# A change to a kernel

A Trainium2 kernel in raw Bass. Each change is traced through the code before it is run; then its result is given, and at the end why.

## The inputs

From the reference program:

~~~python
kernel_name = 'mk_recurrent_d1_jaxref_r8_3e0b0f'
~~~

The reference program's inputs, by name, type and shape:

~~~text
L0_attn_x: float32 [8, 512, 128]
L0_attn_Wq: float32 [128, 128]
L0_attn_Wk: float32 [128, 128]
L0_attn_Wv: float32 [128, 128]
L0_attn_Wo: float32 [128, 128]
L0_attn_compressibility: float32 [16, 1, 1]
L0_attn_phase_threshold: float32 [16, 1, 1]
L0_ffn_norm1_w: float32 [128]
L0_ffn_norm2_w: float32 [128]
L0_ffn_wq: float32 [128, 128]
L0_ffn_wk: float32 [128, 128]
L0_ffn_wv: float32 [128, 128]
L0_ffn_wo: float32 [128, 128]
L0_ffn_router_w: float32 [128, 8]
L0_ffn_sh_gate: float32 [128, 256]
L0_ffn_sh_up: float32 [128, 256]
L0_ffn_sh_down: float32 [256, 128]
L0_ffn_e_gate: float32 [8, 128, 256]
L0_ffn_e_up: float32 [8, 128, 256]
L0_ffn_e_down: float32 [8, 256, 128]
~~~

## The kernel

This version passes the check below. Parts that the changes do not touch are left out, as marked.

~~~python
import concourse.bass as bass
from concourse import mybir
from contextlib import ExitStack
B, L, D = 8, 512, 128
H, HD = 16, 8
E, F = 8, 256
NE = E + 1
NT = L // 128
NG = H // 4
VW = 12
NFH = F // 128
PAIRS = [(0, 2), (0, 0), (0, 1), (1, 0), (1, 1), (2, 0)]
COPIES = {"Q": (slice(0, 3), slice(3, 5), slice(5, 6)), "K": (slice(1, 6, 2), slice(2, 5, 2), slice(0, 1))}
HP = H // 2
HALF = 64
ROW_ADD = HD * len(PAIRS)
RUNS = {"X": (0, 2), "W": (2, 4), "Y": (4, 6), "Z": (6, 8)}
PADDED = 4
MASKED = -10000.0
NEVER = -1e30
STAGE1 = [(g, "all", [j]) for g in range(NG) for j in range(NT)]
STAGE2 = [(g, kind, js) for g in range(NG) for kind, js in (("first", [0]), ("second", [1]), ("rest", [3, 2]))]
ATTENTION = STAGE1 + STAGE2
N1, UNITS = len(STAGE1), len(ATTENTION)
SLOTS = 4
def width(n):
    _g, kind, js = ATTENTION[n]
    return L if kind == "all" else sum(L - 128 * j for j in js)
# ... lines 29 to 38 stand in the diff
spread(MAX["Z"], {5: 3, 6: 4, 7: 4, 8: 5})
PLACES[3].insert(2, "outT")
PLACES[5].insert(2, "maxT_Y")
PLACES[9] += ["maxT_Z"]
PLACES[16] += ["hT", "xnT"]
PLACES[17] += ["Q2"]
PLACES[18] += ["K2"]
PLACES[19] += ["V2", ("oT2", 0)]
PLACES[20] += [("oT2", 1), ("oT2", 2)]
PLACES[21] += [("oT2", 3)]
PLACES[22] += ["ctxT2"]
PLACES[23] += ["proj2"]
PLACES[25] += ["Q1"]
PLACES[26] += ["h2T"]
PLACES[27] += ["logits", "K1"]
PLACES[EXPERT] += ["suffix"]
PLACES[EXPERT + 1] += [("oT1", 0), "combT", ("oT1", 1)]
PLACES[EXPERT + 3] += [("oT1", 2), ("oT1", 3)]
spread(MAX["X"], {EXPERT + e: n for e, n in enumerate((0, 0, 5, 4, 4, 3))})
spread(MAX["W"], {EXPERT + 5 + e: n for e, n in enumerate((2, 6, 6, 2))})
PLACES[EXPERT + 4].insert(2, "V1")
PLACES[EXPERT + 4].insert(4, "ctxT1")
# ... lines 61 to 84 stand in the diff
        self.total = [(len(self.order) + 1) // 2, len(self.order) // 2]
        self.before = before
    def __call__(self, name):
        n = self.at[name]
        return n % 2, self.before[n % 2] + n // 2
    def row(self, it):
        later = Uses.__new__(Uses)
# ... lines 92 to 99 stand in the diff
O_USES = (2 * NG // 2 + 1, 2 * NG // 2)
WEIGHED = 2 * len(STAGE2)
DOWNS = NE + 1
DEPTH = 3
SPLIT_STEPS = 8
STORED = 3 * 2 * 16
def program(nc, x, par, n1w, n2w, w1, w2, router, w_gu, w_dn, out):
    dt, ALU, ACT, AX = mybir.dt, mybir.AluOpType, mybir.ActivationFunctionType, mybir.AxisListType
    fp32, fp32r, bf16 = dt.float32, dt.float32r, dt.bfloat16
    ctx_ = ExitStack()
    with ctx_:
        def sb(name, shape, t=fp32):
            return ctx_.enter_context(nc.sbuf_tensor(name, shape, t))
        def sem(name):
            return ctx_.enter_context(nc.semaphore(name))
# ... lines 115 to 156 left out
        count = {run: 2 * (p1 - p0) * NT for run, (p0, p1) in RUNS.items()}
        mh = {run: sb("mh" + run, [128, 2, n], bf16) for run, n in count.items()}
        mT = {run: sb("mT" + run, [2 * n, 128], bf16) for run, n in count.items()}
# ... lines 160 to 198 left out
        S = [pb("S0", 1024), pb("S1", 1024)]
# ... lines 200 to 202 left out
        m_full, m_read = [sem("m_full0"), sem("m_full1")], [sem("m_read0"), sem("m_read1")]
# ... lines 204 to 214 left out
        max_ready = {run: sem("max_ready" + run) for run in RUNS}
# ... lines 216 to 218 left out
        row_in = {run: sem("row_in" + run) for run in RUNS}
# ... lines 220 to 237 left out
        def read(u, name):
            k, n = u(name)
            return m_read[k], n + 2
# ... lines 241 to 243 left out
        def wait_apart(engine, semaphore, value):
            engine.wait_ge(semaphore, value)
            engine.sem_inc(passed, 1)
# ... lines 247 to 250 left out
        def store_part(engine, name, i, part):
            at = COPIES[name[0]][part]
            copies = len(range(*at.indices(len(PAIRS))))
            for r in range(2):
                engine.dma_start(scratch[name][r, at].rearrange("c p n -> p c n"),
                                 parts[i % 2][HALF * r:HALF * r + HALF, part:part + 1, :].broadcast_to([HALF, copies, L]))\
                    .then_inc(stored[name], 16)
        def load_stack(engine, name, bt):
            engine.wait_ge(stored[name], (bt + 1) * STORED)
            if name == "K2" and (not isinstance(bt, int) or bt > 0):
# ... lines 261 to 267 left out
        def _(sp):
            sp.dma_start(xin[:, :, :], x_t[0]).then_inc(xin_in, 16)
            sp.dma_start(pars[:, :, :], par).then_inc(par_in, 16)
            sp.dma_start(n1s[:, :], n1w).then_inc(n_in, 16)
            sp.dma_start(n2s[:, :], n2w).then_inc(n_in, 16)
            sp.dma_start(rts[:, :], router).then_inc(w_in, 16)
            def restack(name, i, bt):
                sp.wait_ge(parts_ready, bt * 4 + i + 1)
                for part in range(3):
                    store_part(sp, name, i, part)
                load_stack(sp, name, bt)
            def maxima_rows(run):
                per, (p0, p1) = count[run] // 2, RUNS[run]
                for part in range(2):
                    for r in range(2):
                        at, i = HALF * r + ROW_ADD + part, 2 * part + r
                        sp.dma_start(stack["Q2"][at:at + 1, p0:p1, :].rearrange("o h (t n) -> o (h t) n", n=128),
                                     mT[run][i * per:(i + 1) * per, :]).then_inc(row_in[run], 16)
            def prepare(u, bt, it=None):
                if it is None:
                    for i, name in enumerate(("Q2", "K2")):
                        for part, (ready, value) in enumerate((read(u, name), (second_part, i + 1), (parts_ready, i + 1))):
                            wait_apart(sp, ready, value)
                            store_part(sp, name, i, part)
                    for name in ("Q2", "K2"):
                        load_stack(sp, name, bt)
                else:
                    for k in range(2):
                        wait_apart(sp, s_full[k], it * S_USES + N1)
                    restack("Q2", 0, bt)
                    restack("K2", 1, bt)
                    for k in range(2):
                        wait_apart(sp, s_full[k], it * S_USES + UNITS)
# ... lines 301 to 307 stand in the diff
                    for i, name in ((2, "Q1"), (3, "K1")):
                        sp.wait_ge(parts_ready, i + 1)
                        for part in range(3):
                            store_part(sp, name, i, part)
            def spread_weights(u, it):
                wait_apart(sp, *read(u, "combT"))
                sp.dma_start(weights_of, cT[:, :]).then_inc(cb_stored, 16)
                wait_apart(sp, cb_stored, it * 16 + 16)
                for e in range(E):
                    sp.dma_start(CB[:, e, :], weights_of[e:e + 1, :].broadcast_to([128, L])).then_inc(cb_full[e], 16)
            def store(u, it, name):
                wait_apart(sp, *read(u, name))
                sp.dma_start(out_t[bass.ds(it, 1)].rearrange("o p t d -> (o p) t d"), xres[:, :, :]).then_inc(written, 16)
                wait_apart(sp, written, it * 16 + 16)
            def row(u, it, following):
                if following:
                    wait_apart(sp, xn_ready, it + 1)
                    sp.dma_start(xin[:, :, :], x_t[bass.ds(it + 1, 1)].rearrange("o p t d -> (o p) t d")).then_inc(xin_in, 16)
# ... lines 326 to 334 stand in the diff
                if it == 0:
                    sp.wait_ge(setup, 2)
                    for name in ("Q1", "K1"):
                        load_stack(sp, name, 0)
                if following:
                    prepare(u, it + 1, it)
                else:
                    spread_weights(u, it)
                    store(u, it, "outL")
            sp.wait_ge(kset, 4)
            prepare(FIRST, 0)
            for it in range(B):
                row(ROWS[it], it, it < B - 1)
        @block.gpsimd
        def _(pool):
            g = nc.gpsimd
# ... lines 351 to 368 left out
            def split_steps(u, name, bt, following):
                i = ("Q2", "K2", "Q1", "K1").index(name)
                s, p, c = split[i % 2], parts[i % 2], bt * SPLIT_STEPS + 2 * i - 4
                wait_apart(pool, *read(u, name))
# ... lines 373 to 380 left out
            def weigh_expert(it, e):
                k, c = score_use(it, 2 * (EXPERT + e) + 1)
# ... lines 383 to 387 left out
            def row(u, it, following):
# ... lines 389 to 391 left out
                wait_apart(pool, *read(ROWS[it - 1] if it else FIRST, "V1"))
                if it > 0:
                    wait_apart(pool, *full(ROWS[it - 1] if it else FIRST, "suffix"))
# ... lines 395 to 397 left out
                for n in range(N1, UNITS):
                    if following and n == 18:
                        steps = split_steps(u, "Q2", it + 1, True)
                    if following and n == 21:
                        steps = split_steps(u, "K2", it + 1, True)
                    if following and 18 <= n < 24:
                        next(steps)
                for e in range(1, NE - 1):
                    if following and e < 3:
# ... lines 407 to 414 left out
            for name in ("Q1", "K1"):
                for _step in split_steps(FIRST, name, 0, False):
# ... lines 417 to 420 left out
        def _(act):
# ... lines 422 to 432 left out
            def evacuate(u, name, dst, **scale):
                k, _n = u(name)
                act.wait_ge(*full(u, name))
                a.activation(dst, M[k][0:dst.shape[0], 0:dst.shape[-1]], ACT.Identity, **scale).then_inc(m_read[k], 1)
# ... lines 437 to 441 left out
            def projection(u, name, bt):
                i = ("Q2", "K2", "Q1", "K1").index(name)
                k, _n = u(name)
                scale = {"Q2": {"scale": HD ** -0.5}, "Q1": {"scale": qs1[:, :]}}.get(name, {})
                if i >= 2:
                    act.wait_ge(stored[("Q2", "K2")[i - 2]], (bt + 1) * STORED)
                elif not isinstance(bt, int) or bt > 0:
                    act.wait_ge(stored[("Q1", "K1")[i]], bt * STORED)
# ... lines 450 to 452 left out
            def take(u, name, bt):
                if name[:5] == "maxT_":
                    evacuate(u, name, mT[name[5]][:, :])
                elif name == "xnT":
                    evacuate(u, name, xnT[:, :])
                elif name == "hT":
                    evacuate(u, name, hT[:, :], scale=n1s[:, :])
                elif name == "h2T":
                    k, _n = u(name)
                    act.wait_ge(*full(u, name))
                    a.activation(h2T[:, :], M[k][:, :], ACT.Identity, scale=n2s[:, :])
                    a.activation(h2hi[:, :], M[k][:, :], ACT.Identity, scale=n2s[:, :]).then_inc(m_read[k], 1)
                elif name in ("ctxT2", "ctxT1"):
                    evacuate(u, name, ctxT[:, :])
                elif name == "proj1":
                    evacuate(u, name, sT[:, :], scale=0.5)
                elif name in ("V2", "V1"):
                    copy_v(u, name, V2 if name == "V2" else V1)
                elif name in ("Q2", "K2", "Q1", "K1"):
                    projection(u, name, bt)
            def acc_out(it, G):
                k, _c = acc_use(it, G)
                last = NT * G + NT - 1 if G < NG else N1 + 3 * (G - NG) + 2
                act.wait_ge(pv_done, it * UNITS + last + 1 + SLOTS)
                a.activation(OS[:, G % NG, :], O[k][:, :], ACT.Copy).then_inc(o_read[k], 1)
            def weights(it, n, q):
# ... lines 479 to 486 left out
                a.activation(PT[:, n % SLOTS, 2 * q * w:2 * q * w + 2 * w].rearrange("p (r n) -> p r n", r=2),
                             S[k][:, :].rearrange("p (r n) -> p r n", r=2)[:, :, 0:w],
                             ACT.Exp if n < N1 else ACT.Sigmoid).then_inc(s_read[k], 1)
            def row(u, it, following):
                bt = it + 1
                outs = {**{NT * G + NT + (2 if G < NG - 1 else 1): G for G in range(NG)}, **{N1 + 3 * g + 6: NG + g for g in range(NG - 2)},
                        UNITS - 1: 2 * NG - 2}
                for n in range(2, UNITS):
                    names = u.places[n]
                    weights(it, n, 0)
                    for name in names[:len(names) // 2]:
                        take(u, name, bt)
                    weights(it, n, 1)
                    if n == N1 + 6:
# ... lines 501 to 503 left out
                    for name in names[len(names) // 2:]:
                        take(u, name, bt)
                    if n == 24:
                        act.wait_ge(*read(u, "proj2"))
                        for t in range(NT):
                            a.activation(h2t[:, t, :], x1[:, t, :], ACT.Square, accum_out=ssum[:, t:t + 1]).then_inc(squared, 1)
                act.wait_ge(*read(u, "logits"))
                a.activation(lp[:, :, :], ld[:, :, :], ACT.Sigmoid).then_inc(exps_ready, 1)
                a.activation(lq[:, :, :], ld[:, :, :], ACT.Sigmoid, scale=-1.0).then_inc(exps_ready, 1)
                for e in range(NE):
                    k, c = score_use(it, 2 * (EXPERT + e))
# ... lines 515 to 521 left out
                    for name in u.places[EXPERT + e]:
                        take(u, name, bt)
# ... lines 524 to 526 left out
                if following:
                    a.activation(warm[:, :], n1s[:, :], ACT.Exp)
                    for q in range(2):
                        weights(it + 1, 0, q)
                    take(u, "maxT_W", bt)
                    for q in range(2):
                        weights(it + 1, 1, q)
                act.wait_ge(out_scaled, it + 1)
                a.activation(gT[:, :], O[0][:, :], ACT.Tanh, scale=0.5).then_inc(o_read[0], 1)
            tau()
            act.wait_ge(n_in, 32)
            for n in FIRST.places:
                for name in FIRST.places[n]:
                    if name == "Q1":
                        act.wait_ge(tau_step, 5)
                        a.activation(pt[7][:, 0:H], pt[6][:, 0:H], ACT.Sigmoid).then_inc(tau_step, 1)
                        act.wait_ge(scaled, 1)
                    if name == "V2":
                        act.wait_ge(setup, 1)
                    take(FIRST, name, 0)
                    if name == "V2":
                        act.wait_ge(tau_step, 3)
                        a.activation(pt[3][:, :], pt[2][:, :], ACT.Ln).then_inc(tau_step, 1)
                        act.wait_ge(gu_in, 32)
                        for i in range(2):
                            a.activation(wgu_hi[:, :, i * F:i * F + F], gu_raw[i], ACT.Copy).then_inc(gu_hi, 1)
            for n in range(2):
                for q in range(2):
                    weights(0, n, q)
            for it in range(B):
                row(ROWS[it], it, it < B - 1)
        @block.vector
        def _(dve):
            v = nc.vector
            steps = [0]
            def step(ins, apart=False):
                ins.then_inc(dve_step, 1)
                steps[0] += 1
                if apart:
                    wait_apart(dve, dve_step, steps[0])
                else:
                    dve.wait_ge(dve_step, steps[0])
            def norm_stats(bt):
                dve.wait_ge(xin_in, bt * 16 + 16)
                for t in range(NT):
                    last = v.bn_stats(stats[:, t, :], xin[:, t, :])
                step(last, apart=True)
# ... lines 574 to 578 left out
                inverse_root(rinv[:, 0:2, :], root[:, 0:2, :], newton[:, :, :])
            def inverse_root(y, x, t):
                step(v.tensor_scalar(y.bitcast(dt.int32), x.bitcast(dt.int32), 1, None, ALU.logical_shift_right))
                step(v.tensor_scalar(y.bitcast(dt.int32), y.bitcast(dt.int32), -1.0, 1597463007.0, ALU.mult, ALU.add))
                for _i in range(3):
                    step(v.tensor_tensor(t, y, x, ALU.mult))
                    step(v.scalar_tensor_tensor(t, t, -0.5, y, ALU.mult, ALU.mult))
                    step(v.scalar_tensor_tensor(y, t, 1.5, y, ALU.add, ALU.mult))
            def norm_apply(bt):
                for dst, i, ready in ((ht, 1, h_ready), (xn, 0, xn_ready)):
                    for t in range(NT):
                        last = v.tensor_scalar(dst[:, t, :], xin[:, t, :], mv[:, t, 0:1], rinv[:, i, t:t + 1],
                                               ALU.subtract, ALU.mult)
                    last.then_inc(ready, 1)
            def maximum(u, name):
                _m, h, t = name
# ... lines 595 to 602 stand in the diff
                src = nmax[:, :, p0:p1, :].rearrange("p r h t -> p r (h t)")
                hi, lo = (dst[:, part, :].rearrange("p (r n) -> p r n", r=2) for part in range(2))
                step(v.tensor_copy(hi, src))
                v.tensor_tensor(lo, src, hi, ALU.subtract).then_inc(ready, 1)
            def attention_out(u, name, t):
                k, _n = u((name, t))
                w = M[k][:, :].rearrange("p (g q c) -> p (g q) c", g=NG, c=32)
                dve.wait_ge(*full(u, (name, t)))
                if name == "oT1":
                    step(v.tensor_tensor(dsum[:, t, :], w[:, :, HD], dcorr[:, t, :], ALU.add))
                    v.tensor_tensor(corr[:, t, :].rearrange("p (h d) -> p h d", h=H), w[:, :, 0:HD],
                                    corr[:, t, :].rearrange("p (h d) -> p h d", h=H), ALU.add).then_inc(m_read[k], 1)
                    step(v.reciprocal(rden[:, t, :], dsum[:, t, :]))
                    dve.wait_ge(*read(u, (name, t)))
                    v.tensor_tensor(ctxs[:, t, :].rearrange("p (h d) -> p h d", h=H),
# ... lines 618 to 629 left out
            def router(u, it):
# ... lines 631 to 633 left out
                step(v.tensor_reduce(lsum[:, :], lp[:, :, :], AX.X, ALU.add))
# ... lines 635 to 639 left out
                v.tensor_tensor(dtop[:, :], top[:, :, 0], top[:, :, 1], ALU.subtract).then_inc(gap_ready, 1)
                for t in range(NT):
                    last = v.max_index(topi[:, t, :], top[:, t, :], lp[:, t, :])
                step(last)
                step(v.tensor_copy(topf[:, :, :], topi[:, :, :]))
            def combine(it):
                dve.wait_ge(top_ready, it + 1)
                for i, half in ((0, 0.5), (1, -0.5)):
                    last = v.tensor_scalar(wtop[:, i, :], wgap[:, :], half, 0.5, ALU.mult, ALU.add)
                step(last)
                shape = [128, NT, E]
                for i, dst in ((0, lp), (1, lq)):
                    step(v.tensor_tensor(dst[:, :, :], iota_f[:, :].unsqueeze(1).broadcast_to(shape),
                                         topf[:, :, i:i + 1].broadcast_to(shape), ALU.is_equal))
                    step(v.tensor_tensor(dst[:, :, :], dst[:, :, :], wtop[:, i, :].unsqueeze(2).broadcast_to(shape), ALU.mult))
# ... lines 655 to 661 stand in the diff
                        dve.wait_ge(*read(u, "suffix"))
                    attention_out(u, *name)
                elif name == "proj2":
                    dve.wait_ge(*full(u, name))
                    dve.wait_ge(carried, it + 1)
                    v.tensor_tensor(x1[:, :, :].rearrange("p t d -> p (t d)"), M[k][:, :],
                                    x1[:, :, :].rearrange("p t d -> p (t d)"), ALU.add).then_inc(m_read[k], 1)
                elif name == "logits":
                    dve.wait_ge(*full(u, name))
                    lg = M[k][:, 0:NT * E].rearrange("p (t e) -> p t e", t=NT)
                    step(v.tensor_reduce(lmax[:, :], lg, AX.X, ALU.max))
                    v.tensor_tensor(ld[:, :, :], lg, lmax[:, :].unsqueeze(2).broadcast_to([128, NT, E]),
                                    ALU.subtract).then_inc(m_read[k], 1)
                    router(u, it)
                elif name == "suffix":
                    dve.wait_ge(*full(u, name))
                    v.tensor_tensor(corr[:, :, :].rearrange("p t (h d) -> p t h d", h=H),
                                    M[k][:, :].rearrange("p (t h d) -> p t h d", t=NT, h=H),
                                    cneg[:, :].unsqueeze(1).unsqueeze(3).broadcast_to([128, NT, H, HD]),
                                    ALU.mult).then_inc(m_read[k], 1)
                elif name in ("outT", "outL"):
                    dve.wait_ge(*full(u, name))
                    dve.wait_ge(xres_in, it * 16)
                    v.tensor_tensor(xres[:, :, :].rearrange("p t d -> p (t d)"), M[k][:, :],
                                    xres[:, :, :].rearrange("p t d -> p (t d)"), ALU.add).then_inc(m_read[k], 1)
                elif name == "combT":
                    dve.wait_ge(*full(u, name))
                    v.tensor_copy(cT[:, :], M[k][0:E, :]).then_inc(m_read[k], 1)
            def out_by_s(it):
                dve.wait_ge(down_done, (it + 1) * DOWNS + DEPTH)
                dve.wait_ge(*read(ROWS[it], "proj1"))
# ... lines 693 to 696 left out
            last_of = {run: max(n for n, names in PLACES.items() if MAX[run][-1] in names) for run in ("X", "W")}
# ... lines 698 to 701 left out
                step(v.tensor_tensor(bsplit[:, 2, :], pt[5][:, 0:H], bsplit[:, 1, :], ALU.subtract))
                step(v.tensor_tensor(bparts[:, :, :], bparts[:, :, :], bsplit[:, :, :], ALU.mult))
                step(v.tensor_reduce(brow[:, :], bparts[:, :, :].rearrange("p a (h r) -> p h a r", r=2), AX.XY, ALU.add))
                step(v.tensor_scalar(never[:, :], below[:, :], NEVER, None, ALU.mult))
                v.tensor_copy(stack["Q1"][:, :, :], brow[:, :].unsqueeze(2).broadcast_to([128, HP, L])).then_inc(setup, 1)
                dve.wait_ge(counted, 2)
                v.tensor_copy(iota_f[:, :], iota_i[:, :])
                step(v.tensor_copy(rest_f[:, :], rest_i[:, :]))
                dve.wait_ge(tau_step, 6)
                step(v.scalar_tensor_tensor(cneg[:, :], pt[7][:, 0:H], 1.0, pt[7][:, 0:H], ALU.subtract, ALU.mult))
                step(v.tensor_tensor(dcorr[:, :, :], rest_f[:, :].unsqueeze(2).broadcast_to([128, NT, H]),
                                     cneg[:, :].unsqueeze(1).broadcast_to([128, NT, H]), ALU.mult))
                step(v.tensor_scalar(dcorr[:, :, :], dcorr[:, :, :], -2.5e-7, None, ALU.add))
            def row(u, it, following):
                bt = it + 1
# ... lines 717 to 724 stand in the diff
                        out_by_s(it - 1)
                    if n == 1 and it > 0:
# ... lines 727 to 733 stand in the diff
                    norm_apply(bt)
                for n in range(N1, UNITS):
                    weigh(it, n, 0)
                    for name in u.places[n]:
                        if name != "logits":
                            take(u, it, name)
                    if n == 24:
                        dve.wait_ge(squared, (it + 1) * NT)
                        step(v.tensor_scalar(root[:, 2, :], ssum[:, :], 1.0 / D, 1e-6, ALU.mult, ALU.add))
                        inverse_root(rinv[:, 2, :], root[:, 2, :], newton[:, 0, :])
                        for t in range(NT):
                            last = v.tensor_scalar(h2t[:, t, :], x1[:, t, :], rinv[:, 2, t:t + 1], None, ALU.mult)
                        last.then_inc(h2_ready, 1)
                    if n == 26:
                        dve.wait_ge(*read(u, "h2T"))
                        v.tensor_tensor(h2lo[:, :], h2T[:, :], h2hi[:, :], ALU.subtract).then_inc(h2r_ready, 1)
                    weigh(it, n, 1)
                take(u, it, "logits")
                for e in range(NE):
                    work = u.places[EXPERT + e]
                    early = len(work) * 4 // 6 if e > 1 else 2
                    if e > 0:
                        for name in work[:early]:
                            take(u, it, name)
                    k, c = score_use(it, 2 * (EXPERT + e))
                    k2, c2 = score_use(it, 2 * (EXPERT + e) + 1)
                    dve.wait_ge(s_read[k], c + 2)
                    dve.wait_ge(s_full[k2], c2 + 1)
                    v.tensor_tensor(AB[e % DEPTH], AB[e % DEPTH], S[k2][:, :], ALU.mult).then_inc(s_read[k2], 1)
                    if e == 0:
                        take(u, it, "suffix")
                        combine(it)
                    if e > 0:
                        for name in work[early:]:
# ... lines 768 to 774 stand in the diff
                                AB[(NE - 1) % DEPTH].rearrange("p (f n) -> p f n", f=NFH),
                                CB[:, E - 1, :].unsqueeze(1).broadcast_to([128, NFH, L]), ALU.mult).then_inc(routed_last, 1)
                if not following:
                    out_by_s(it)
                    out_gated(it)
                    take(u, it + 1, "outL")
            for k in range(2):
                dve.sem_inc(m_read[k], 1)
                dve.sem_inc(s_read[k], 1)
            norm_stats(0)
            norm_apply(0)
            dve.wait_ge(tau_step, 2)
            v.tensor_scalar(pt[2][:, :], pt[1][:, :], 1.0, None, ALU.add).then_inc(tau_step, 1)
            v.memset(V2[:, :, :, :], 0.0)
            step(v.memset(V1[:, :, :, :], 0.0))
            v.memset(V2[:, :, :, HD:HD + 1], 1.0)
            v.memset(V1[:, :, :, HD:HD + 1], 1.0).then_inc(setup, 1)
            for i, name in enumerate(("Q2", "K2")):
                s, p = split[i], parts[i]
                dve.wait_ge(*read(FIRST, name))
# ... lines 795 to 799 left out
            step(v.tensor_scalar(pt[4][:, :], pt[2][:, :], -1.0, None, ALU.add))
            step(v.tensor_scalar(pt[5][:, :], pt[4][:, :], 0.0, None, ALU.is_equal))
            step(v.tensor_tensor(pt[6][:, :], pt[4][:, :], pt[5][:, :], ALU.add))
            step(v.reciprocal(pt[6][:, :], pt[6][:, :]))
            step(v.tensor_tensor(pt[6][:, :], pt[6][:, :], pt[3][:, :], ALU.mult))
            step(v.tensor_tensor(pt[6][:, :], pt[6][:, :], pt[5][:, :], ALU.add))
            step(v.tensor_tensor(pt[6][:, :], pt[6][:, :], pt[1][:, :], ALU.mult))
            step(v.scalar_tensor_tensor(pt[6][:, :], pars[:, 0, :], 0.0, pt[6][:, :], ALU.max, ALU.add))
            step(v.tensor_scalar(pt[6][:, :], pt[6][:, :], 1e-6, None, ALU.add))
            step(v.reciprocal(pt[5][:, :], pt[6][:, :]))
            step(v.tensor_scalar(pt[3][:, :], pt[5][:, :], 2.0, None, ALU.mult))
            v.tensor_scalar(qs1[:, :], pt[3][:, H:H + 1], HD ** -0.5, None, ALU.mult).then_inc(scaled, 1)
            step(v.scalar_tensor_tensor(pt[4][:, :], pars[:, 1, :], -1.0, pt[3][:, :], ALU.mult, ALU.mult))
            v.scalar_tensor_tensor(pt[6][:, :], pt[3][:, :], MASKED, pt[4][:, :], ALU.mult, ALU.add).then_inc(tau_step, 1)
            for k in range(2):
                v.memset(O[k][:, :], 0.0).then_inc(o_read[k], 1)
            dve.wait_ge(shaped, 4)
            step(v.tensor_copy(identb[:, :], ident[:, :]))
# ... lines 818 to 826 stand in the diff
        def _(pe):
            t_ = nc.tensor
            order, current = [], [None]
            def begin(u, name):
                if u is not current[0]:
                    assert current[0] is None or order == current[0].order
                    order.clear()
                    current[0] = u
                order.append(name)
                assert u.order[len(order) - 1] == name, (name, u.order[len(order) - 1])
                k, _n = u(name)
                pe.wait_ge(*free(u, name))
                return k
            def transposed(u, name, src):
                k = begin(u, name)
                for t in range(NT):
# ... lines 843 to 852 left out
            def maximum(u, name):
                k = begin(u, name)
                _m, h, t = name
                a, hp = HALF * (h % 2), h // 2
                if u is not FIRST and (name in MAX["X"] or name in MAX["W"]):
                    t_.matmul(M[k][:, :], stack["Q2"][:, hp, t * 128:t * 128 + 128], KX[:, h % 2, hp, :],
                              start=True, stop=True).then_inc(m_full[k], 1)
                    return
                t_.matmul(M[k][:, :], stack["Q2"][a:a + ROW_ADD, hp, t * 128:t * 128 + 128], stack["K2"][a:a + ROW_ADD, hp, :],
                          start=True, stop=True).then_inc(m_full[k], 1)
            def maxima_T(u, name, src, ready, n):
                pe.wait_ge(ready, n + 1)
                k = begin(u, name)
                t_.matmul(M[k][0:src.shape[1] * src.shape[2], 0:128], src[:, :, :], identb[:, :], start=True, stop=True)\
                    .then_inc(m_full[k], 1)
# ... lines 868 to 872 left out
            def scores(it, n, q):
# ... lines 874 to 876 left out
                key, query = ("K2", "Q2") if n < N1 else ("K1", "Q1")
                hp, at = 2 * g + q, 0
                if n >= N1:
# ... lines 880 to 883 left out
                for j in js:
                    i0 = 0 if n < N1 else 128 * j
                    for r in range(2):
                        rows = slice(HALF * r, HALF * r + HALF)
                        last = t_.matmul(S[k][:, 512 * r + at:512 * r + at + L - i0],
                                         stack[key][rows, hp, 128 * j:128 * j + 128],
                                         stack[query][rows, hp, i0:L], start=n < N1, stop=True, skip_group_check=n >= N1)
                    at += L - i0
                last.then_inc(s_full[k], 1)
            def with_v(it, n, half=None):
                g, _kind, js = ATTENTION[n]
                G, V, w = (g, V2, width(n)) if n < N1 else (NG + g, V1, width(n))
# ... lines 896 to 898 left out
                if n >= N1:
                    pe.wait_ge(weighed, it * WEIGHED + 2 * (n - N1) + 2)
# ... lines 901 to 903 left out
                at = 0
                for j in js:
                    i0, i1 = (128 * j if n >= N1 else 0, L) if half is None else (half * L // 2, (half + 1) * L // 2)
                    if n < N1:
                        at = i0
                    for q in range(4):
                        last = t_.matmul(O[k][32 * q:32 * q + VW, i0:i1], V[:, j, 4 * g + q, :],
                                         PT[:, n % SLOTS, w * q + at:w * q + at + i1 - i0],
                                         start=(j == 0), stop=(NT - 1 in js and j == js[-1] and half != 0))
                    at += i1 - i0
                if half != 0:
                    last.then_inc(pv_done, 1)
            def second_product(it, e):
                if e == 0:
                    pe.wait_ge(o_read[0], it * O_USES[0] + NG + 1)
                    k, c = score_use(it, 2 * EXPERT + 1)
# ... lines 920 to 929 left out
            def expert(it, e):
                for i in range(2):
                    k, c = score_use(it, 2 * (EXPERT + e) + i)
                    pe.wait_ge(s_read[k], c + 1)
                    for f in range(NFH):
                        cols = slice(i * F + f * 128, i * F + f * 128 + 128)
                        dst = S[k][:, f * 512:f * 512 + 512]
                        t_.matmul(dst, wgu_hi[:, e, cols], h2hi[:, :], start=True, stop=False)
                        t_.matmul(dst, wgu_hi[:, e, cols], h2lo[:, :], start=False, stop=False)
                        last = t_.matmul(dst, wgu_lo[:, e, cols], h2hi[:, :], start=False, stop=True)
                        if f == NFH - 1:
                            last.then_inc(s_full[k], 1)
                        yield
                if e >= 2:
                    yield from second_product(it, e - 2)
            def wait_read(u, earlier, name):
                if u(earlier)[0] != u(name)[0]:
# ... lines 947 to 954 stand in the diff
                        else:
                            pe.wait_ge(stacked_KX, bt * 32)
# ... lines 957 to 963 stand in the diff
                elif name == "hT":
                    pe.wait_ge(h_ready, bt + 1)
                    transposed(u, name, ht)
                elif name in ("Q2", "K2", "Q1", "K1"):
                    if name == "Q2":
                        if u is FIRST:
                            pe.wait_ge(w_in, 48)
                        wait_read(u, "hT", name)
                    if name == "Q1":
                        wait_read(u, "xnT", name)
                    w, src = (w2s, hT) if name[1] == "2" else (w1s, xnT)
                    projected(u, name, w[:, 0 if name[0] == "Q" else 1, :], src)
                elif name in ("V2", "V1"):
                    projected_v(u, name, (w2s if name == "V2" else w1s)[:, 2, :], hT if name == "V2" else xnT)
                elif name[0] in ("oT2", "oT1"):
# ... lines 979 to 1026 left out
            def first_scores(it):
                pe.wait_ge(stacked["K2"], (it + 1) * 32)
                pe.wait_ge(row_in["X"], (it + 1) * 64)
                for q in range(2):
                    scores(it, 0, q)
            def row(u, it, following):
                v_at = {n: n - 2 for n in range(2, N1 + 2)} | {n: n - 3 for n in range(N1 + 3, UNITS)}
                for name in u.places[1]:
                    work(u, it, name)
                for n in range(2, UNITS):
                    if n == N1 - 1:
                        pe.wait_ge(setup, 2)
                    for run, (p0, _p1) in RUNS.items():
                        if n == NT * (p0 // 2) and n:
                            pe.wait_ge(row_in[run], (it + 1) * 64)
                    if n == N1:
                        for name in ("Q1", "K1"):
                            pe.wait_ge(stacked[name], (it + 1) * 32)
                    names = u.places[n]
                    for i in range(4):
                        if i % 2 == 0:
                            scores(it, n, i // 2)
                        elif v_at.get(n, N1) < N1 and v_at[n] % NT > 0:
# ... lines 1050 to 1052 left out
                        for name in names[len(names) * i // 4:len(names) * (i + 1) // 4]:
                            work(u, it, name)
                with_v(it, UNITS - 3)
                pe.wait_ge(h2r_ready, it + 1)
                for e in range(NE):
                    names = u.places[EXPERT + e]
                    steps = 6 if e >= 2 else 4
                    for i, _step in enumerate(expert(it, e)):
                        if e == 0 and i < 2:
                            with_v(it, UNITS - 2 + i)
                        for name in names[len(names) * i // steps:len(names) * (i + 1) // steps]:
                            work(u, it, name)
                if following:
                    first_scores(it + 1)
                for _step in second_product(it, NE - 2):
                    pass
                if following:
                    work(u, it, "maxT_W")
                    for q in range(2):
                        scores(it + 1, 1, q)
                    for name in ROWS[it + 1].places[0]:
                        work(ROWS[it + 1], it + 1, name)
                for t in range(NT):
                    last = t_.matmul(O[0][:, t * 128:t * 128 + 128], x1[:, t, :], ident[:, :], start=False, stop=False)
                last.then_inc(down_done, 1)
                for _step in second_product(it, NE - 1):
                    pass
                if not following:
                    work(u, it, "outL")
                    assert order == u.order
            pe.wait_ge(shaped, 4)
            for n in FIRST.places:
                for name in FIRST.places[n]:
                    work(FIRST, -1, name)
            pe.wait_ge(dn_in, 16)
            pe.wait_ge(pv_done, SLOTS)
            first_scores(0)
            for q in range(2):
                scores(0, 1, q)
            for name in ROWS[0].places[0]:
                work(ROWS[0], 0, name)
            for it in range(B):
                row(ROWS[it], it, it < B - 1)
_INS = ["x", "par", "n1w", "n2w", "w1", "w2", "router", "w_gu", "w_dn"]
def kernel(L0_attn_x, L0_attn_Wq, L0_attn_Wk, L0_attn_Wv, L0_attn_Wo, L0_attn_compressibility, L0_attn_phase_threshold,
           L0_ffn_norm1_w, L0_ffn_norm2_w, L0_ffn_wq, L0_ffn_wk, L0_ffn_wv, L0_ffn_wo, L0_ffn_router_w,
           L0_ffn_sh_gate, L0_ffn_sh_up, L0_ffn_sh_down, L0_ffn_e_gate, L0_ffn_e_up, L0_ffn_e_down):
    import numpy as np
    import concourse.bacc as bacc
    from concourse import mybir as mb
    from concourse.bass_utils import run_bass_kernel_spmd
    def per_head(v):
        v = np.asarray(v).reshape(H)
        return np.concatenate([np.broadcast_to(v, (128, H)), np.repeat(v, HD)[channels, None]], axis=1)
    channels = np.arange(D).reshape(HP, 2, HD).transpose(1, 2, 0).reshape(D)
# ... lines 1108 to 1130 left out
~~~

## The check

Each version is built for the chip and then run in the instruction-level simulator with its race detector on. The run must end, and the outputs must be finite and agree with the reference within bounds. A version can fail by a data race, a semaphore race, a deadlock, NaN or inf, wrong values, a read of memory that it has not written, or a refusal by the build. The simulator fills memory that was never written with NaN and refuses most reads of bytes that still belong to an earlier tile.

## Change 1, to the kernel above

~~~diff
--- before.py
+++ after.py
@@ -29,10 +29,10 @@
 MAX = {run: [("max", 2 * hp + r, t) for hp in range(*pairs) for t in range(NT) for r in range(2)] for run, pairs in RUNS.items()}
 EXPERT, END = UNITS, UNITS + NE
 PLACES = {n: [] for n in range(END + 1)}
-def spread(work, counts, places=PLACES):
+def spread(work, counts):
     at = 0
     for n, count in counts.items():
-        places[n] += work[at:at + count]
+        PLACES[n] += work[at:at + count]
         at += count
     assert at == len(work)
 spread(MAX["Y"], {0: 1, 1: 3, 2: 4, 3: 4, 4: 4})
@@ -61,24 +61,15 @@
 PLACES[EXPERT + 5].insert(2, "proj1")
 PLACES[EXPERT + 6].insert(2, "maxT_X")
 PLACES[END] += ["maxT_W", "outL"]
-CLOSING, OPENING = MAX["W"][:8], [("own", h, t) for _m, h, t in MAX["W"][8:]]
-LATE = {"maxT_W", *MAX["W"][8:]}
 START = PLACES | {16: ["hT"], 18: ["K2", "xnT"], UNITS - 1: PLACES[UNITS - 1] + ["V1"],
                   EXPERT + 4: [w for w in PLACES[EXPERT + 4] if w != "V1"],
                   EXPERT + 5: [w for w in PLACES[EXPERT + 5] if w not in MAX["W"]],
-                  EXPERT + 6: CLOSING[:1] + ["maxT_X"] + CLOSING[1:], EXPERT + 7: [], EXPERT + 8: []}
-OPEN = PLACES | {n: [] for n in range(N1)}
-spread(OPENING, {0: 2, 1: 3, 2: 3}, OPEN)
-spread(MAX["Y"], {2: 2, 3: 4, 4: 5, 5: 5}, OPEN)
-spread(MAX["Z"], {6: 4, 7: 4, 8: 4, 9: 4}, OPEN)
-OPEN[3].insert(1, "maxT_W0")
-OPEN[6].insert(2, "maxT_Y")
-OPEN[10] += ["maxT_Z"]
+                  EXPERT + 6: MAX["W"][:1] + ["maxT_X"] + MAX["W"][1:], EXPERT + 7: [], EXPERT + 8: []}
 AHEAD = {"xnT", "hT", "Q2", "K2", "V2", "Q1", "K1", "V1", "maxT_X", *MAX["X"], "maxT_W", *MAX["W"]}
 class Uses:
-    def __init__(self, own, following, before=(0, 0), behind=True, places=PLACES, without=()):
+    def __init__(self, own, following, before=(0, 0), behind=True, places=PLACES):
         here = {"outT": own and behind, "outL": own and not following}
-        self.places = {n: [w for w in work if w not in without and here.get(w, following if w in AHEAD else own)]
+        self.places = {n: [w for w in work if here.get(w, following if w in AHEAD else own)]
                        for n, work in places.items()}
         self.order = [w for n in sorted(self.places) for w in self.places[n]]
         self.at = {name: n for n, name in enumerate(self.order)}
@@ -92,8 +83,8 @@
         later.places, later.order, later.at, later.total = self.places, self.order, self.at, self.total
         later.before = tuple(b + it * t for b, t in zip(self.before, self.total))
         return later
-FIRST = Uses(False, True, without=LATE, places=START)
-ROW0 = Uses(True, True, FIRST.total, behind=False, places=OPEN)
+FIRST = Uses(False, True, places=START)
+ROW0 = Uses(True, True, FIRST.total, behind=False)
 LOOP = Uses(True, True, tuple(f + r for f, r in zip(FIRST.total, ROW0.total)))
 ROWS = [ROW0] + [LOOP.row(it - 1) for it in range(1, B - 1)] + [Uses(True, False, LOOP.row(B - 2).before)]
 S_USES = UNITS + NE
@@ -301,7 +292,7 @@
                     spread_weights(u, it)
                     restack("Q1", 2, bt)
                     restack("K1", 3, bt)
-                for run in ("X",) if it is None else ("X", "W"):
+                for run in ("X", "W"):
                     wait_apart(sp, *read(u, "maxT_" + run))
                     maxima_rows(run)
                 if it is None:
@@ -326,9 +317,6 @@
                 if it > 0:
                     store(u, it - 1, "outT")
                 sp.dma_start(xres[:, :, :], x_t[bass.ds(it, 1)].rearrange("o p t d -> (o p) t d")).then_inc(xres_in, 16)
-                if it == 0:
-                    wait_apart(sp, *read(u, "maxT_W0"))
-                    maxima_rows("W")
                 for run in ("Y", "Z"):
                     wait_apart(sp, *read(u, "maxT_" + run))
                     maxima_rows(run)
@@ -595,8 +583,8 @@
                 k, _n = u(name)
                 dve.wait_ge(*full(u, name))
                 v.tensor_reduce(nmax[:, h % 2, h // 2, t:t + 1], M[k][:, :], AX.X, ALU.max, negate=True).then_inc(m_read[k], 1)
-            def maxima_parts(u, run, blocks):
-                dst, ready = mh[run], max_ready[run]
+            def maxima_parts(u, run):
+                blocks, dst, ready = MAX[run], mh[run], max_ready[run]
                 for b in blocks[-2:]:
                     dve.wait_ge(*read(u, b))
                 p0, p1 = RUNS[run]
@@ -655,7 +643,7 @@
                 v.tensor_tensor(comb[:, :, :], lp[:, :, :], lq[:, :, :], ALU.add).then_inc(comb_ready, 1)
             def take(u, it, name):
                 k, _n = u(name)
-                if name[0] in ("max", "own"):
+                if name[0] == "max":
                     maximum(u, name)
                 elif name[0] in ("oT1", "oT2"):
                     if name == ("oT1", 0):
@@ -717,8 +705,6 @@
                 for n in range(N1):
                     for name in u.places[n]:
                         take(u, it, name)
-                    if OPENING[-1] in u.places[n]:
-                        maxima_parts(u, "W", OPENING)
                     if it == 0 and n == 10:
                         constants()
                     if n == 0 and it > 0:
@@ -727,7 +713,7 @@
                         out_gated(it - 1)
                     for run in ("Y", "Z"):
                         if MAX[run][-1] in u.places[n]:
-                            maxima_parts(u, run, MAX[run])
+                            maxima_parts(u, run)
                 if following:
                     norm_stats(bt)
                     dve.wait_ge(carried, it + 1)
@@ -768,7 +754,7 @@
                             take(u, it, name)
                     for run in last_of:
                         if following and EXPERT + e == last_of[run]:
-                            maxima_parts(u, run, MAX[run])
+                            maxima_parts(u, run)
                 dve.wait_ge(s_read[1], it * S_USES + S_USES + 1)
                 dve.wait_ge(cb_full[E - 1], it * 16 + 16)
                 v.tensor_tensor(AB[(NE - 1) % DEPTH].rearrange("p (f n) -> p f n", f=NFH),
@@ -818,9 +804,10 @@
             dve.sem_inc(down_done, DEPTH)
             for name in MAX["X"]:
                 maximum(FIRST, name)
-            maxima_parts(FIRST, "X", MAX["X"])
-            for name in CLOSING:
-                maximum(FIRST, name)
+            for run in ("X", "W"):
+                for name in MAX[run]:
+                    maximum(FIRST, name)
+                maxima_parts(FIRST, run)
             for it in range(B):
                 row(ROWS[it], it, it < B - 1)
         @block.tensor
@@ -947,8 +934,8 @@
                     pe.wait_ge(*read(u, earlier))
             def work(u, it, name):
                 bt = it + 1
-                if name[0] in ("max", "own"):
-                    if name == MAX["X"][0] and name[0] == "max":
+                if name[0] == "max":
+                    if name == MAX["X"][0]:
                         pe.wait_ge(stacked["Q2"], (bt + 1) * 32)
                         if u is FIRST:
                             pe.wait_ge(stacked["K2"], 32)
@@ -957,7 +944,7 @@
                     maximum(u, name)
                 elif name[:5] == "maxT_":
                     run = name[5]
-                    maxima_T(u, name, mh[run], max_ready[run], bt if run in ("X", "W") and name[6:] != "0" else it)
+                    maxima_T(u, name, mh[run], max_ready[run], bt if run in ("X", "W") else it)
                 elif name == "xnT":
                     pe.wait_ge(xn_ready, bt + 1)
                     transposed(u, name, xn)
~~~

### Trace

1. The diff, hunk by hunk.
   - `spread` loses its `places` argument and writes only `PLACES`.
   - `CLOSING`, `OPENING`, `LATE`, `OPEN` and the "own" names go. `START[EXPERT + 6]` becomes W[0], "maxT_X", W[1:]. `Uses` loses `without`.
   - `FIRST` and `ROW0` are rebuilt, so the order of uses of `M[0]`/`M[1]` and the `m_full`/`m_read` counts change.
   - SP: `prepare` serves X and W also when `it is None`; the `maxT_W0` block in `row` goes (`row_in["W"]`, `stack["Q2"]`).
   - DVE: `maxima_parts` takes its blocks from `MAX[run]`; the `take` test is "max" only; the OPENING call in `row` goes; calls follow the new signature.
   - DVE opening: a loop over X and W replaces the old `maxima_parts` and `CLOSING` lines.
   - PE: the "own" tests go, and so does the "0" suffix of the `maxT_` wait.

2. Order of `FIRST`. Here N1 = 16, UNITS = EXPERT = 28. Names kept are those in `AHEAD`: hT 0, Q2 1, K2 2, xnT 3, V2 4, Q1 5, K1 6, V1 7. X has 16 blocks (2 pairs x 4 t x 2 r), spread 5, 4, 4, 3 at places 30 to 33. V1 is taken out of place 32 and the own names are filtered, so X[0..15] are uses 8 to 23. At place 33 the W names are removed. Place 34 gives W[0] = 24, maxT_X = 25, W[1..15] = 26 to 40, and END gives maxT_W = 41. The total is 42, 21 per bank, and `ROW0.before` follows from `FIRST.total`. The order is complete and has no duplicates.

3. Names left over: does anything printed still name `OPENING`, `CLOSING`, `OPEN` or "maxT_W0"? Each printed use stands in a removed line. `FIRST` reads START and `ROW0` reads the default PLACES, where Y and Z are spread as for the other rows. No name is dangling.

4. W maxima for row 0, SP side. Formerly `row(0)` waited for maxT_W0 and stored the W rows. Now `prepare(FIRST, 0)` does it: `wait_apart(sp, *read(u, "maxT_W"))`, then `maxima_rows("W")`, four DMAs into `row_in["W"]`, giving 64. PE waits for `(it + 1) * 64` at n = NT * (2 // 2) = 4, with p0 = 2. For it = 0 this is 64 and is met; later rows add 64 each. The count closes.

5. W maxima, PE side. `maxima_T` waits for `max_ready["W"]` >= n + 1 with n = bt = 0 for `FIRST` (it = -1). `maxima_parts(FIRST, "W")` gives 1. In row 0, W again goes with bt = 1 and wants 2, supplied by the `last_of["W"]` call. The former ROW0 opening contribution is gone together with its reader, so this closes too.

6. DVE opening. The hunk keeps two context lines, `for name in MAX["X"]:` / `maximum(FIRST, name)`, and then adds `for run in ("X", "W"):` / `for name in MAX[run]:` / `maximum(FIRST, name)`. The run of DVE calls is therefore X[0..15], X[0..15] once more, parts X, W[0..15], parts W. The header's ten new lines agree with both loops being present. PE's `FIRST.places` holds each X name only once. Does the second pass do harm?

7. By hand, for bank 0. `read` gives (k, n + 2), and one initial `sem_inc` stands on each `m_read[k]`. X[0] is use 8: n = 4. X[14] is use 22: n = 11, and after its first reduce `m_read[0]` = 1 + 12 = 13 = `read(X[14])`. W[0] is use 24, bank 0, n = 12, and `begin` does `pe.wait_ge(*free(u, name))`. The helper's line is left out. The pattern of `read` and the initial increment put the release of bank 0 for use 24 at 13, and nothing of the second pass can be in that count.

8. Second pass, X[0]: `dve.wait_ge(*full(u, name))` asks for the old fill of use 8, long met, so it does not wait. Then `v.tensor_reduce(nmax[...], M[k][:, :], AX.X, ALU.max, negate=True)` reads all of `M[0]`. Meanwhile PE, released at 13, issues W[0]: `t_.matmul(M[k][:, :], ..., start=True, stop=True)` over the same bank. Does anything order this read with that write? DVE's last needed fill is X[15] (use 23, bank 1); W[0]'s `m_full[0]` increment is not waited for until the W pass. PE waits for no increment of the repeated X[0]. Neither direction has an edge. The accesses share one PSUM bank and all four quadrants; the Trainium skill's PSUM page states that such an overlap is not arbitrated and must be guarded by semaphore per bank and quadrant.

9. The same on bank 1. PE's next use is maxT_X, which waits for `max_ready["X"]`. `maxima_parts` gives that only after the second pass, so bank 1 is not rewritten while X[1], X[3] and so on are repeated. The collision is on bank 0: W[0] is written once during or around repeats X[0], X[2] up to X[14].

10. Counts afterwards. The repeats add 8 to each `m_read`: bank 0 is 13 + 8 = 21 before W[0] has been reduced. W[1] (use 26, bank 0) wants 14, which should be W[0]'s read; it is met by the repeated X[0]. PE may thus overwrite W[0] before DVE reduces it, and the surplus persists through every row, releasing banks early against DVE and ACT. That is also a semaphore fault, but on PE it acts after maxT_X, which is behind the second pass.

11. Could it hang instead? All waits are >=, the surplus only releases earlier, and the second pass waits for fills already made. PE's W[0] needs no further DVE work beyond pass one, and maxT_X gets its `max_ready` after pass two. No cycle is found.

12. Values. The repeated X reduces write `nmax` from whatever bank 0 and bank 1 hold then: X[14] or W[0], and X[15]. The row maxima of X are thus replaced by those of other blocks, so Exp shifts are wrong as well. This comes later than the unordered bank access, which stands in the very first reduce of the second pass.

13. Weighing: the removal of the opening split itself is consistent in names, orders, `row_in` and `max_ready`. The duplicated X pass is the fault. The first thing met is the read of `M[0]` by repeated X[0] against the W[0] matmul, unordered on every schedule. Premature `m_read` releases and wrong maxima follow. A data race on the PSUM bank is the forecast.

Verdict before the run: it fails with a data race (chance of passing: 3 in 100).

### Result

The version failed with a data race.

~~~text
PsumBankConflict: PSUM bank conflict (core 0): DVE READ(M0) and the earlier PE WRITE(M0) both use PSUM bank 6, partitions 0-31, and nothing orders them: the earlier instruction is PE instruction #37 and engine DVE is only synchronized with PE instructions through #36.
Prior Instruction I-6812 :  PE Matmult wait:S[m_read0]>=13 out=[dt.float32@M0_set:[[512, 128], [1, 512]]] in=[dt.bfloat16@stackK2_set+1024:[[4096, 48], [1, 512]], dt.bfloat16@stackQ2_set+1024:[[4096, 48], [1, 128]]] start_tensor_calc=True stop_tensor_calc=True tile_size=(64, 128) tile_position=(0, 0)  update:S[m_full0]++1
Current Instruction I-3491 : DVE TensorReduce wait:S[m_full0]>=5 out=[dt.float32@nmax_set:[[64, 128], [1, 1]]] in=[dt.float32@M0_set:[[512, 128], [1, 512]]] op=AluOpType.max axis=AxisListType.X negate=True  update:S[m_read0]++1
~~~

## Trying a fix

Steps 6 to 8 found it: DVE's TensorReduce with `wait:S[m_full0]>=5` is the repeated X[0], fill n = 4 counted from zero. PE's Matmult with `wait:S[m_read0]>=13` is W[0], use 24. Only one X pass may stand; the old loop's two lines must go, leaving the run loop.

~~~diff
--- before.py
+++ after.py
@@ -803,6 +803,4 @@
             step(v.tensor_copy(identb[:, :], ident[:, :]))
             dve.sem_inc(down_done, DEPTH)
-            for name in MAX["X"]:
-                maximum(FIRST, name)
             for run in ("X", "W"):
                 for name in MAX[run]:
~~~

DVE then reduces each block of `FIRST` once in PE's order, so `m_read0` reaches 13 at X[14] and 14 only after W[0]. The sixteen surplus increments and the wrong `nmax` values vanish together. The W path of the opening gives one `max_ready` and 64 on `row_in["W"]`, as `row(0)` expects. The remaining risk is a second fault in the opening's new order that the early stop hid, perhaps in a left-out line; none is visible. Chance of passing: 93 in 100.

The patched version passed the check.

In the text before the run, the fill of X[0] is n = 4 counted from zero, which makes it the fifth fill of `M[0]` and gives the wait for 5. The pass shows that the race detector finds no unordered access in the patched version and that the opening's new order builds, ends and agrees with the reference in the simulator; the patched version was not run on a chip. The patch cures the fault by removing the second reads and their increments, and adds no wait. It gives up neither an overlap nor a part of the change, and the printed code shows no other doubled pass to mend.

## Why change 1 failed

The deciding rule comes from the code: each fill of `M[k]` is to get one `m_read` increment, from the engine that reads it, and that increment frees the bank for the next use. Before the change one loop reduced the X blocks once each and another the `CLOSING` blocks, so every read stood behind its own fill and ahead of the release that it gave.

By the Trainium skill's PSUM page, a TensorE write and a VectorE read at once in one bank and quadrant raise `PSUM_COLLISION` and mostly give wrong read data.

The trace in hindsight. The forecast of a data race was right, and by the real cause. Step 6 decided it, by reading the two context lines as kept; steps 7 and 8 carried it to the pair in the message. Step 7 rested on the left-out `free` helper; the message's wait bears its count out. The surplus `m_read` increments of step 10 and the wrong `nmax` of step 12 follow from the code but were never reached; both go with the same deletion. The failing run stopped at the conflict and left step 11's finding of no hang untested for that version; the patched version ran to its end, which also bears out the counts of steps 4 and 5.

To carry over. When a diff folds a loop into a wider one, check that the old loop's context lines are gone, and count one consumer increment per fill: a second pass waits on counts already met and runs against the producer's next write to the bank.
